# A change to a kernel

A Trainium2 kernel in Tile for eight cores. Each change is traced through the code before it is run; then its result is given, and at the end why.

## The inputs

From the reference program:

~~~python
kernel_name = 'mk_seq_postln_d1_jaxref_r8_c134c4'
~~~

The reference program's inputs, by name, type and shape, before any split over the cores:

~~~text
L0_attn_x: bfloat16 [4, 512, 256]
L0_attn_w_q: bfloat16 [256, 2048]
L0_attn_b_q: bfloat16 [2048]
L0_attn_w_down: bfloat16 [256, 64]
L0_attn_b_down: bfloat16 [64]
L0_attn_w_up: bfloat16 [64, 1024]
L0_attn_b_up: bfloat16 [1024]
L0_attn_w_o: bfloat16 [2048, 256]
L0_attn_b_o: bfloat16 [256]
L0_attn_qn_w: bfloat16 [128]
L0_attn_kn_w: bfloat16 [128]
L0_attn_gate_w: bfloat16 [16, 128, 128]
L0_attn_gate_b: bfloat16 [16, 128]
L0_ffn_w1: bfloat16 [1024, 256]
L0_ffn_b1: bfloat16 [1024]
L0_ffn_w2: bfloat16 [256, 1024]
L0_ffn_b2: bfloat16 [256]
~~~

## The kernel

This version passes the check below.

~~~python
import math
import numpy as np
import ml_dtypes
from concourse import bass, mybir
F32 = mybir.dt.float32
BF16 = mybir.dt.bfloat16
I32 = mybir.dt.int32
ACT = mybir.ActivationFunctionType
ALU = mybir.AluOpType
AX = mybir.AxisListType
H, KV, D, T, NQ, C = 16, 4, 128, 512, 256, 256
KCOL = [0, 256, 448, 576, 640]
QOFF = [0, 64, 128, 192]
def input_shard_spec():
    return {"L0_attn_x": (("core_a", "core_b"), None, None)}
def _bf(a):
    return np.ascontiguousarray(a).astype(ml_dtypes.bfloat16)
def _tables():
    pos = np.arange(T, dtype=np.float64)
    inv = 1.0 / 10000.0 ** (np.arange(0, D, 2, dtype=np.float64) / D)
    j = np.arange(D) // 2
    ang = inv[(2 * j) % 64][:, None] * pos[None, :]
    cos = np.cos(ang)
    sgn = np.where(np.arange(D) % 2 == 0, 1.0, -1.0)[:, None]
    sin = np.sin(ang) * sgn
    ktab = np.concatenate([cos, sin], 1)
    start = 2.0 ** (-2.0 ** (-(math.log2(H) - 3)))
    slopes = [start * start ** i for i in range(H)]
    i = np.arange(NQ)
    kk = np.arange(128)
    dist = 2 * i[None, :] - kk[:, None]
    alibi = np.stack([np.where(dist >= -1, np.exp(-s * np.maximum(dist, -1)), 0.0) for s in slopes], 1)
    par_tabs = []
    for par in range(2):
        q = 2 * i + par
        k = np.arange(T)
        caus = np.where(k[None, :] <= q[:, None], 0.0, -1e30)
        eye = (k[None, :] == q[:, None]).astype(np.float64)
        par_tabs.append(np.concatenate(
            [caus[:128, :256], caus[128:], eye[:128, :256], eye[128:],
             cos[:, par::2], sin[:, par::2]], 1))
    ptab = np.stack(par_tabs)
    swap = np.zeros((128, 128))
    swap[np.arange(128), np.arange(128) ^ 1] = 1.0
    msel = np.zeros((128, 128))
    mdup = np.zeros((128, 128))
    for p in range(128):
        msel[p if p < 64 else (p - 64) ^ 1, p] = 1.0
        mdup[p % 64, p] = 1.0
        mdup[64 + p % 64, p] = 1.0
    misc = np.concatenate([np.eye(128), swap, msel, mdup], 1)
    sw64 = np.arange(64) ^ 1
    ksel = np.concatenate([cos[:64], sin[sw64]], 0)
    qsel = np.stack([np.concatenate([cos[:64, par::2], sin[sw64][:, par::2]], 0) for par in range(2)])
    oneh = np.zeros((16, 16, 128))
    for a in range(16):
        oneh[a, a, :] = 1.0
    return ktab, alibi, ptab, misc, oneh, ksel, qsel
def kernel(tc, ins, outs):
    nc = tc.nc
    x = ins["L0_attn_x"]
    g = {k.replace("L0_attn_", "").replace("L0_ffn_", "f_"): v for k, v in ins.items()}
    out = outs[0]
    ktab_n, alibi_n, ptab_n, misc_n, oneh_n, ksel_n, qsel_n = _tables()
    ktab_d = nc.inline_tensor(_bf(ktab_n), name="c_ktab")
    alibi_d = nc.inline_tensor(_bf(alibi_n), name="c_alibi")
    ptab_d = nc.inline_tensor(_bf(ptab_n), name="c_ptab")
    misc_d = nc.inline_tensor(_bf(misc_n), name="c_misc")
    oneh_d = nc.inline_tensor(_bf(oneh_n), name="c_oneh")
    ksel_d = nc.inline_tensor(np.ascontiguousarray(ksel_n, dtype=np.float32), name="c_ksel")
    qsel_d = nc.inline_tensor(np.ascontiguousarray(qsel_n, dtype=np.float32), name="c_qsel")
    pid = nc.partition_id()
    par = pid % 2
    import contextlib
    es = contextlib.ExitStack()
    with es:
        cst = es.enter_context(tc.sbuf_pool(name="cst", bufs=1))
        wk = es.enter_context(tc.sbuf_pool(name="wk", bufs=2))
        pbig = es.enter_context(tc.psum_pool(name="pbig", bufs=2))
        psm = es.enter_context(tc.psum_pool(name="psm", bufs=3))
        def big(name):
            return pbig.tile([128, 4, 256], F32, name=name, tag="big")
        def sm(name, shape, dt=F32):
            return psm.tile(shape, dt, name=name, tag="sm")
        ones = cst.tile([128, 512], BF16, name="ones")
        nc.vector.memset(ones[:].bitcast(F32), float(np.array([0x3F803F80], np.uint32).view(np.float32)[0]))
        keep = psm.tile([128, 512], F32, name="sums", tag="keep", bufs=1)
        def warm(n, dst=None):
            for _ in range(n):
                nc.tensor.matmul(keep[:, 64:512] if dst is None else dst, ones[:, 0:128], ones[:, 0:448], start=True, stop=True)
        ET = mybir.EngineType
        with tc.manual_schedule(engines={ET.PE, ET.Activation, ET.Pool}):
            wqsel = cst.tile([128, 3, 128], BF16, name="wqsel")
            nc.vector.memset(wqsel[:, 2, :], 0.0)
            xt = cst.tile([128, 4, C], BF16, name="xt")
            nc.sync.dma_start(out=xt[:], in_=x[0].rearrange("(n p) c -> p n c", p=128))
            misc = cst.tile([128, 4, 128], BF16, name="misc")
            nc.scalar.dma_start(out=misc[:], in_=misc_d[:, :].rearrange("p (a b) -> p a b", a=4))
            xq = cst.tile([128, 2, C], BF16, name="xq")
            nc.gpsimd.dma_start(out=xq[:], in_=x[0].rearrange("(t p two) c -> two p t c", two=2, p=128)[bass.ds(par, 1)].squeeze(0))
            wdn = cst.tile([128, 2, 64], BF16, name="wdn")
            nc.sync.dma_start(out=wdn[:], in_=g["w_down"][:, :].rearrange("(n p) c -> p n c", p=128))
            bdn = cst.tile([64, 1], BF16, name="bdn")
            nc.scalar.dma_start(out=bdn[:], in_=g["b_down"][:].unsqueeze(1))
            wup = cst.tile([65, 1024], BF16, name="wup")
            nc.sync.dma_start(out=wup[0:64, :], in_=g["w_up"][:, :])
            nc.scalar.dma_start(out=wup[64:65, :], in_=g["b_up"][:].unsqueeze(0))
            nw = cst.tile([128, 2], BF16, name="nw")
            nc.gpsimd.dma_start(out=nw[:, 1:2], in_=g["kn_w"][:].unsqueeze(1))
            nc.gpsimd.dma_start(out=nw[:, 0:1], in_=g["qn_w"][:].unsqueeze(1))
            wq_r = g["w_q"][:, :].rearrange("(n p) c -> p n c", p=128)
            nc.sync.dma_start(out=wqsel[:, 0:2, 0:64], in_=wq_r[:, :, 0:64])
            nc.scalar.dma_start(out=wqsel[0:1, 2, 0:64], in_=g["b_q"][0:64].unsqueeze(0))
            nc.scalar.preload_act_table(ACT.Sqrt)
            kself = cst.tile([128, T], F32, name="kself")
            nc.sync.dma_start(out=kself[:], in_=ksel_d[:, :])
            qself = cst.tile([128, NQ], F32, name="qself", tag="qself")
            nc.gpsimd.dma_start(out=qself[:], in_=qsel_d[bass.ds(par, 1), :, :].squeeze(0))
            ptab = cst.tile([128, 2048], BF16, name="ptab")
            nc.gpsimd.dma_start(out=ptab[:, 0:768], in_=ptab_d[bass.ds(par, 1), :, 0:768].squeeze(0))
            wq = cst.tile([128, 2, 2048], BF16, name="wq", tag="wq")
            bq = cst.tile([128, 2048], BF16, name="bq", tag="bq")
            nc.vector.memset(bq[:].bitcast(F32), 0.0)
            nc.sync.dma_start(out=wq[:, :, 0:512], in_=wq_r[:, :, 0:512])
            nc.sync.dma_start(out=bq[0:1, :], in_=g["b_q"][:].unsqueeze(0))
            ktab = cst.tile([128, 2, T], BF16, name="ktab")
            nc.sync.dma_start(out=ktab[:], in_=ktab_d[:, :].rearrange("p (a b) -> p a b", a=2))
            for c4 in range(1, 4):
                nc.sync.dma_start(out=wq[:, :, c4 * 512:(c4 + 1) * 512], in_=wq_r[:, :, c4 * 512:(c4 + 1) * 512])
            nc.gpsimd.dma_start(out=ptab[:, 768:2048], in_=ptab_d[bass.ds(par, 1), :, 768:2048].squeeze(0))
            oneh = cst.tile([16, 16, 128], BF16, name="oneh")
            nc.sync.dma_start(out=oneh[:], in_=oneh_d[:, :, :])
            w1 = cst.tile([128, 8, C], BF16, name="w1")
            w2 = cst.tile([128, 2, 1024], BF16, name="w2")
            alibi = cst.tile([128, H, 256], BF16, name="alibi", tag="alibi")
            gw = cst.tile([128, H, D], BF16, name="gw")
            wo = cst.tile([128, H, C], BF16, name="wo")
            gbr = cst.tile([16, 128], BF16, name="gbr")
            rows = cst.tile([128, 1536], BF16, name="rows")
            def late_loads():
                nc.vector.memset(w1[0:1, 0, 0:1], 0.0)
                nc.sync.dma_start(out=w1[:], in_=g["f_w1"][:, :].rearrange("(n p) c -> p n c", p=128))
                nc.sync.dma_start(out=w2[:], in_=g["f_w2"][:, :].rearrange("(n p) c -> p n c", p=128))
                nc.sync.dma_start(out=alibi[:], in_=alibi_d[:, :, :])
                nc.sync.dma_start(out=gw[:], in_=g["gate_w"][:, :, :].rearrange("h d e -> d h e"))
                nc.sync.dma_start(out=gbr[:], in_=g["gate_b"][:, :])
                nc.sync.dma_start(out=wo[:], in_=g["w_o"][:, :].rearrange("(h p) c -> p h c", p=128))
                nc.sync.dma_start(out=rows[0:1, 0:1024], in_=g["f_b1"][:].unsqueeze(0))
                nc.sync.dma_start(out=rows[0:1, 1024:1280], in_=g["f_b2"][:].unsqueeze(0))
                nc.sync.dma_start(out=rows[0:1, 1280:1536], in_=g["b_o"][:].unsqueeze(0))
            ident = misc[:, 0, :]
            swap = misc[:, 1, :]
            cb = cst.tile([128, 4], F32, name="cb")
            nc.vector.memset(cb[:, 0:1], -30.0)
            nc.vector.memset(cb[:, 1:2], 1e-6)
            nc.vector.memset(cb[:, 2:3], 1e-5)
            neg30, eps6, eps5, junk = cb[:, 0:1], cb[:, 1:2], cb[:, 2:3], cb[:, 3:4]
            onesf = cst.tile([128, 128], F32, name="onesf")
            nc.vector.memset(onesf[:], 1.0)
            lat = cst.tile([65, T], BF16, name="lat")
            nc.vector.memset(lat[64:65, :], 1.0)
            v1 = cst.tile([128, 4, KV, 129], BF16, name="v1")
            nc.gpsimd.memset(v1[:, :, :, 128:129], 1.0)
            def touch(func, dep):
                nc.scalar.activation(junk, dep, func, scale=0.0)
            def swapped(dst, src):
                d = dst.rearrange("p (j two) -> p j two", two=2)
                v = src.rearrange("p (j two) -> p j two", two=2)
                nc.gpsimd.tensor_copy(out=d[:, :, 0], in_=v[:, :, 1])
                nc.gpsimd.tensor_copy(out=d[:, :, 1], in_=v[:, :, 0])
            wsel = cst.tile([65, 128], BF16, name="wsel")
            nc.gpsimd.tensor_copy(out=wsel[:, 0:64], in_=wup[:, 0:64])
            swapped(wsel[:, 64:128], wup[:, 0:64])
            mdupf = cst.tile([128, 128], F32, name="mdupf")
            nc.gpsimd.tensor_copy(out=mdupf[:], in_=misc[:, 3, :])
            for c in range(3):
                swapped(wqsel[:, c, 64:128], wqsel[:, c, 0:64])
            nc.gpsimd.memset(rows[:].bitcast(F32), 0.0)
            warm(8)
            xT = cst.tile([128, 2, T], BF16, name="xT")
            xTp = sm("xTp", [128, 2, T], BF16)
            for c in range(2):
                for n in range(4):
                    nc.tensor.transpose(xTp[:, c, n * 128:(n + 1) * 128], xt[:, n, c * 128:(c + 1) * 128], ident)
                nc.vector.tensor_copy(out=xT[:, c, :], in_=xTp[:, c, :])
            warm(2)
            lat_lo = cst.tile([64, T], BF16, name="lat_lo")
            latp = sm("latp", [64, T])
            for c in range(2):
                nc.tensor.matmul(latp[:], wdn[:, c, :], xT[:, c, :], start=(c == 0), stop=(c == 1))
            nc.vector.tensor_scalar(lat[0:64, :], latp[:], bdn[:], None, ALU.add)
            nc.vector.scalar_tensor_tensor(lat_lo[:], latp[:], bdn[:], lat[0:64, :], ALU.add, ALU.subtract)
            xqT = cst.tile([128, 2, NQ], BF16, name="xqT")
            xqTp = sm("xqTp", [128, 2, NQ], BF16)
            for n in range(2):
                for c in range(2):
                    nc.tensor.transpose(xqTp[:, c, n * 128:(n + 1) * 128], xq[:, n, c * 128:(c + 1) * 128], ident)
            nc.vector.tensor_copy(out=xqT[:], in_=xqTp[:])
            idf = cst.tile([128, 128], F32, name="idf")
            nc.vector.tensor_copy(out=idf[:], in_=ident)
            krr = cst.tile([128, KV, 2, T], BF16, name="krr")
            kw = cst.tile([128, 2, T], BF16, name="kw", tag="kw")
            ssk = cst.tile([128, 16], F32, name="ssk")
            rks = cst.tile([128, 16], F32, name="rks")
            rk = cst.tile([128, 16], F32, name="rk")
            ssq = keep[:, 0:32].rearrange("p (a b) -> p a b", a=2)
            sskp = keep[:, 32:48]
            nwsp = keep[:, 48:50]
            ksb = cst.tile([128, KV, T], BF16, name="ksb", tag="ksb")
            ksq = {}
            def k_sq(kv):
                q = wk.tile([128, T], BF16, name="sqk", bufs=4)
                if kv == 0:
                    nc.scalar.activation(q[:], kp01v[:, 0:512], ACT.Square)
                else:
                    nc.gpsimd.tensor_tensor(q[:], ksb[:, kv, :], ksb[:, kv, :], ALU.mult)
                ksq[kv] = q
            def k_sumsq(kv):
                for K in range(4):
                    nc.tensor.matmul(sskp[:, kv * 4 + K:kv * 4 + K + 1], ksq[kv][:, K * 128:(K + 1) * 128], ones[:, 0:1], start=True, stop=True)
            def k_norm(kvs):
                sl = slice(kvs[0] * 4, kvs[-1] * 4 + 4)
                nc.scalar.activation(ssk[:, sl], sskp[:, sl], ACT.Sqrt, bias=eps6, scale=1.0 / D)
                nc.vector.reciprocal(rk[:, sl], ssk[:, sl])
                nc.vector.tensor_scalar(rks[:, sl], rk[:, sl], 1.0 / (30.0 * math.sqrt(D)), None, ALU.mult)
            kb = {}
            def k_tab(kv):
                b1 = wk.tile([128, T], BF16, name="kb1", bufs=4)
                b2 = wk.tile([128, T], BF16, name="kb2", bufs=4)
                nc.gpsimd.tensor_tensor(b1[:], ksb[:, kv, :], kw[:, 0, :], ALU.mult)
                nc.gpsimd.tensor_tensor(b2[:], ksb[:, kv, :], kw[:, 1, :], ALU.mult)
                kb[kv] = (b1, b2)
            def k_rope(kv):
                b1, b2 = kb[kv]
                for j, (u, w) in enumerate([(b1, b2), (b2, b1)]):
                    r1 = sm("r1", [128, T])
                    nc.tensor.matmul(r1[:], ident, u[:], start=True, stop=False)
                    nc.tensor.matmul(r1[:], swap, w[:], start=False, stop=True)
                    if kv < 4:
                        nc.scalar.copy(krr[:, kv, j, :], r1[:])
                    else:
                        nc.vector.tensor_copy(out=krr[:, kv, j, :], in_=r1[:])
            qsa = cst.tile([128, 16, NQ], BF16, name="qsa", tag="qsa")
            qss = [qsa[:, 4 * i:4 * i + 4, :] for i in range(4)]
            qps, sqs = {}, {}
            def q_mm(kv):
                qp = big("qp")
                for h in range(4):
                    hc = slice((kv * 4 + h) * 128, (kv * 4 + h + 1) * 128)
                    for c in range(2):
                        nc.tensor.matmul(qp[:, h, :], wq[:, c, hc], xqT[:, c, :], start=(c == 0), stop=False)
                    nc.tensor.matmul(qp[:, h, :], bq[:, hc], ones[:, 0:256], start=False, stop=True)
                qps[kv] = qp
            def q_out(kv):
                nc.scalar.copy(qss[kv], qps[kv][:])
            def q_sq(kv):
                sq = wk.tile([128, 4, NQ], BF16, name="sq")
                nc.vector.tensor_tensor(sq[:], qss[kv], qss[kv], ALU.mult)
                sqs[kv] = sq
            def q_sumsq(kv):
                for h in range(4):
                    for t in range(2):
                        hh = kv * 4 + h
                        nc.tensor.matmul(ssq[:, t, hh:hh + 1], sqs[kv][:, h, t * 128:(t + 1) * 128], ones[:, 0:1], start=True, stop=True)
            rqTs = []
            def q_rms(half):
                sd = wk.tile([128, 2, 8], F32, name="sdq")
                nc.scalar.activation(sd[:], ssq[:, :, half * 8:half * 8 + 8], ACT.Sqrt, bias=eps6, scale=1.0 / D)
                rq = wk.tile([128, 2, 8], F32, name="rq")
                nc.vector.reciprocal(rq[:], sd[:])
                return rq
            def q_rT(rq):
                rqT = wk.tile([8, 256], BF16, name="rqT")
                rqTp = sm("rqTp", [8, 256])
                for t in range(2):
                    nc.tensor.transpose(rqTp[:, t * 128:(t + 1) * 128], rq[:, t, :], idf[:])
                nc.vector.tensor_copy(out=rqT[:], in_=rqTp[:])
                rqTs.append(rqT)
            def v_proj(K):
                vp = sm("vp", [128, 4, 128])
                nc.tensor.matmul(vp[:], lat[:, K * 128:(K + 1) * 128], wup[:, 512:1024], start=True, stop=True)
                nc.scalar.copy(v1[:, K, :, 0:128], vp[:])
            warm(1)
            kzp = sm("kzp", [128, T])
            nc.tensor.matmul(kzp[:], wsel[:], lat[:], start=True, stop=False)
            kp23 = big("kp23")
            kp23v = kp23[:].rearrange("p a b -> p (a b)")
            for kv in (2, 3):
                nc.tensor.matmul(kp23v[:, (kv - 2) * 512:(kv - 1) * 512], wup[:, kv * 128:(kv + 1) * 128], lat[:], start=True, stop=True)
            v_proj(0)
            nc.tensor.matmul(kzp[:], wsel[0:64, :], lat_lo[:], start=False, stop=True)
            kp01 = big("kp01")
            kp01v = kp01[:].rearrange("p a b -> p (a b)")
            nc.tensor.matmul(kp01v[:, 0:512], wup[:, 0:128], lat[:], start=True, stop=False)
            nc.tensor.matmul(kp01v[:, 0:512], wup[0:64, 0:128], lat_lo[:], start=False, stop=True)
            nc.tensor.matmul(kp01v[:, 512:1024], wup[:, 128:256], lat[:], start=True, stop=True)
            nc.tensor.matmul(nwsp, misc[:, 2, :], nw[:], start=True, stop=True)
            q0p = sm("q0p", [128, NQ])
            for c in range(2):
                nc.tensor.matmul(q0p[:], wqsel[:, c, :], xqT[:, c, :], start=(c == 0), stop=False)
            nc.tensor.matmul(q0p[:], wqsel[:, 2, :], ones[:, 0:256], start=False, stop=True)
            nc.scalar.copy(ksb[:, 2:4, :].rearrange("p a b -> p (a b)"), kp23v)
            v_proj(1)
            k_sq(0)
            nc.scalar.copy(ksb[:, 0:2, :].rearrange("p a b -> p (a b)"), kp01v)
            nws = cst.tile([128, 2], F32, name="nws")
            nc.vector.tensor_copy(out=nws[:], in_=nwsp)
            zq = cst.tile([128, NQ], F32, name="zq")
            nc.vector.scalar_tensor_tensor(zq[:], q0p[:], nws[:, 0:1], qself[:], ALU.mult, ALU.mult)
            kz = cst.tile([128, T], F32, name="kz")
            nc.vector.scalar_tensor_tensor(kz[:], kzp[:], nws[:, 1:2], kself[:], ALU.mult, ALU.mult)
            q_mm(0)
            k_sq(2)
            k_sq(3)
            k_sumsq(0)
            k_norm([0])
            qrp = sm("qrp", [128, NQ])
            nc.tensor.matmul(qrp[:], mdupf[:], zq[:], start=True, stop=True)
            rkd = wk.tile([128, 4, 128], F32, name="rkd", bufs=1)
            nc.vector.tensor_tensor(rkd[:], idf[:].unsqueeze(1).to_broadcast([128, 4, 128]), rk[:, 0:4].unsqueeze(2).to_broadcast([128, 4, 128]), ALU.mult)
            qrd = cst.tile([128, NQ], F32, name="qrd")
            nc.vector.tensor_copy(out=qrd[:], in_=qrp[:])
            nc.vector.tensor_scalar(kw[:], ktab[:], nw[:, 1:2], None, ALU.mult)
            late_loads()
            sel = []
            W = [256, 512]
            CO = [0, 256]
            rb0 = cst.tile([128, T], F32, name="rb0")
            def sel_rb():
                rb0p = sm("rb0p", [128, T])
                nc.tensor.matmul(rb0p[:], onesf[:], rkd[:].rearrange("p a b -> p (a b)"), start=True, stop=True)
                nc.scalar.copy(rb0[:], rb0p[:])
            def sel_scores():
                spb = big("spb")
                for t in range(2):
                    w = W[t]
                    sp = spb[:, 2 * t:2 * t + 2, :].rearrange("p a b -> p (a b)")[:, 0:w]
                    nc.tensor.matmul(sp, qrd[:, t * 128:(t + 1) * 128], kz[:, 0:w], start=True, stop=False)
                    nc.tensor.matmul(sp, ident, ptab[:, CO[t]:CO[t] + w], start=False, stop=True)
                for t in range(2):
                    w = W[t]
                    s = cst.tile([128, w], F32, name=f"s_{t}")
                    nc.vector.tensor_tensor(s[:], spb[:, 2 * t:2 * t + 2, :].rearrange("p a b -> p (a b)")[:, 0:w], rb0[:, 0:w], ALU.mult)
                    sel.append(s)
            work = [cst.tile([128, W[t]], F32, name=f"work_{t}") for t in range(2)]
            m8 = [cst.tile([128, 8], F32, name=f"m8_{t}") for t in range(2)]
            def topk_steps():
                for r in range(8):
                    for t in range(2):
                        nc.vector.max(m8[t][:], (sel[t] if r == 0 else work[t])[:])
                    yield
                    if r < 7:
                        for t in range(2):
                            nc.vector.match_replace(work[t][:], m8[t][:], (sel[t] if r == 0 else work[t])[:], -3e38)
                        yield
            tk = topk_steps()
            def topk(n):
                for _ in range(n):
                    next(tk, None)
            sab = cst.tile([128, 4], F32, name="sab")
            wthr = cst.tile([128, 2, 2], F32, name="wthr")
            def w_abs(wi, c):
                w = [w1, w2][wi]
                neg = wk.tile([128, 1024], BF16, name="wabs", bufs=1)
                nc.scalar.activation(neg[:], w[:].rearrange("p a b -> p (a b)")[:, c * 1024:(c + 1) * 1024], ACT.Abs, accum_out=sab[:, wi * 2 + c:wi * 2 + c + 1])
            q_out(0)
            q_sq(0)
            k_tab(0)
            k_sq(1)
            q_mm(1)
            q_out(1)
            q_sq(1)
            k_tab(1)
            k_tab(2)
            k_tab(3)
            q_mm(2)
            q_out(2)
            q_sq(2)
            q_sumsq(0)
            q_mm(3)
            q_sumsq(1)
            rq01 = q_rms(0)
            k_sumsq(2)
            k_sumsq(3)
            k_sumsq(1)
            k_norm([1, 2, 3])
            q_out(3)
            q_sq(3)
            qw = cst.tile([128, 2, NQ], BF16, name="qw")
            nc.vector.tensor_scalar(qw[:], ptab[:, 1536:2048].rearrange("p (a b) -> p a b", a=2), nw[:, 0:1], None, ALU.mult)
            q_rT(rq01)
            q_sumsq(2)
            sel_rb()
            v_proj(2)
            aa, es_, ths, rbs, qns = {}, {}, {}, {}, {}
            def q_bcast(kv):
                rbs[kv] = []
                for hp in range(2):
                    rbp = sm("rbp", [128, 2, NQ])
                    for h in range(2):
                        nc.tensor.matmul(rbp[:, h, :], oneh[0:8, kv % 2 * 4 + hp * 2 + h, :], rqTs[kv // 2][:], start=True, stop=True)
                    rbs[kv].append(rbp)
            def q_norm(kv):
                qn = wk.tile([128, 4, NQ], BF16, name="qn")
                for hp in range(2):
                    nc.vector.tensor_tensor(qn[:, hp * 2:hp * 2 + 2, :], rbs[kv][hp][:], qss[kv][:, hp * 2:hp * 2 + 2, :], ALU.mult)
                a1 = wk.tile([128, 4, NQ], BF16, name="a1", bufs=4)
                a2 = wk.tile([128, 4, NQ], BF16, name="a2", bufs=4)
                nc.vector.tensor_tensor(a1[:], qn[:], qw[:, 0:1, :].to_broadcast([128, 4, NQ]), ALU.mult)
                (nc.gpsimd if kv == 1 else nc.vector).tensor_tensor(a2[:], qn[:], qw[:, 1:2, :].to_broadcast([128, 4, NQ]), ALU.mult)
                aa[kv] = (a1, a2)
            def score(kv, part):
                a1, a2 = aa[kv]
                if part == 0 and kv not in es_:
                    es_[kv] = wk.tile([128, 4, 640], BF16, name="e", bufs=4)
                scp = big("scp")
                flat = scp[:].rearrange("p a b -> p (a b)")
                views = {}
                for K in [(0,), (1,), (2, 3)][part]:
                    n = 256 - 64 * K
                    if K < 2:
                        view = scp[:, :, 0:n]
                    else:
                        view = flat[:, (K - 2) * 512:(K - 2) * 512 + 4 * n].rearrange("p (h q) -> p h q", h=4)
                    for j, a in enumerate([a1, a2]):
                        hs = 2 if K < 2 else 4
                        for hp in range(0, 4, hs):
                            nc.tensor.matmul(view[:, hp:hp + hs, :], krr[:, kv, j, K * 128:(K + 1) * 128], a[:, hp:hp + hs, QOFF[K]:], start=(j == 0), stop=(j == 1))
                    views[K] = view
                for K, view in views.items():
                    nc.scalar.activation(es_[kv][:, :, KCOL[K]:KCOL[K + 1]], view, ACT.Tanh, scale=rks[:, kv * 4 + K:kv * 4 + K + 1])
            def expo(kv):
                e = es_[kv]
                for c0, c1 in [(0, 256), (256, 640)]:
                    nc.scalar.activation(e[:, :, c0:c1], e[:, :, c0:c1], ACT.Exp, bias=neg30, scale=30.0)
            def weigh(kv, eng=None):
                e = es_[kv]
                for K in range(4):
                    n = 256 - 64 * K
                    (nc.gpsimd if eng is None or (eng == "split" and K == 0) else nc.vector).tensor_tensor(e[:, :, KCOL[K]:KCOL[K + 1]], e[:, :, KCOL[K]:KCOL[K + 1]], alibi[:, kv * 4:kv * 4 + 4, 0:n], ALU.mult)
            maskT = cst.tile([128, 640], BF16, name="maskT")
            mb = maskT[:].unsqueeze(1).to_broadcast([128, 4, 640])
            terns = {}
            def w_thr():
                sabp = sm("sabp", [128, 4])
                nc.tensor.matmul(sabp[:], onesf[:], sab[:], start=True, stop=True)
                nc.vector.tensor_reduce(wthr[:, 1, :], sabp[:].rearrange("p (a b) -> p a b", a=2), AX.X, ALU.add)
                nc.vector.tensor_scalar(wthr[:, 0, :], wthr[:, 1, :], 0.5 / (1024 * 256), 0.5e-8, ALU.mult, ALU.max)
                nc.vector.tensor_scalar(wthr[:, 1, :], wthr[:, 0, :], -1.0, None, ALU.mult)
            def w_tern(wi):
                wf = [w1, w2][wi][:].rearrange("p a b -> p (a b)")
                neg = wk.tile([128, 2048], BF16, name="wneg", bufs=2)
                nc.vector.tensor_scalar(neg[:], wf, wthr[:, 1, wi:wi + 1], None, ALU.is_lt)
                nc.vector.tensor_scalar(wf, wf, wthr[:, 0, wi:wi + 1], None, ALU.is_gt)
                (nc.gpsimd if wi == 0 else nc.vector).tensor_tensor(wf, wf, neg[:], ALU.subtract)
                terns[wi] = wf
            def w_trans(wi, half):
                tern = terns[wi]
                tp = sm("wtp", [128, 1024], BF16)
                for b in range(8):
                    if wi == 0:
                        blk = tern[:, b * 256 + half * 128:b * 256 + half * 128 + 128]
                    else:
                        fb = half * 4 + b // 2
                        eh = b % 2
                        blk = tern[:, eh * 1024 + fb * 128:eh * 1024 + fb * 128 + 128]
                    nc.tensor.transpose(tp[:, b * 128:(b + 1) * 128], blk, ident)
                if (wi, half) == (1, 0):
                    nc.vector.tensor_copy(out=wT[wi][:, half * 1024:(half + 1) * 1024], in_=tp[:])
                else:
                    nc.scalar.copy(wT[wi][:, half * 1024:(half + 1) * 1024], tp[:])
            def mask():
                mTp = sm("mTp", [128, 768], BF16)
                mq = []
                for t in range(2):
                    thr = cst.tile([128, 1], F32, name=f"thr_{t}")
                    nc.vector.tensor_scalar(thr[:], m8[t][:, 7:8], -1e20, None, ALU.max)
                    mq.append(thr)
                for t in range(2):
                    m = cst.tile([128, W[t]], BF16, name=f"mq_{t}")
                    nc.vector.scalar_tensor_tensor(m[:], sel[t][:], mq[t][:], ptab[:, 768 + CO[t]:768 + CO[t] + W[t]], ALU.is_ge, ALU.max)
                    mq[t] = m
                for mcol, (t, K) in enumerate([(0, 0), (1, 0), (0, 1), (1, 1), (1, 2), (1, 3)]):
                    nc.tensor.transpose(mTp[:, mcol * 128:(mcol + 1) * 128], mq[t][:, K * 128:(K + 1) * 128], ident)
                nc.vector.tensor_copy(out=maskT[:, 0:256], in_=mTp[:, 0:256])
                nc.vector.tensor_copy(out=maskT[:, 256:576], in_=mTp[:, 320:640])
                nc.vector.tensor_copy(out=maskT[:, 576:640], in_=mTp[:, 704:768])
            yrs, yns, yTs, gps, gts, ygs, dens = {}, {}, {}, {}, {}, {}, {}
            rdA = cst.tile([128, KV, 8], F32, name="rdA")
            den = {}
            def a_mask(kv, eng=None):
                (eng or nc.vector).tensor_tensor(es_[kv][:], es_[kv][:], mb, ALU.mult)
            def a_av(kv):
                p = es_[kv]
                yp = big("yp")
                ya = yp[:].rearrange("p (t a) b -> p t (a b)", t=2)[:, :, 0:387].rearrange("p t (h d) -> p t h d", h=3)
                yb = sm("yb", [128, 2, 129])
                for half in range(2):
                    for t in range(2):
                        for h in range(4):
                            for K in [range(1 + 2 * t), [1 + 2 * t]][half]:
                                q0 = max(QOFF[K], t * 128)
                                c0 = KCOL[K] + q0 - QOFF[K]
                                m = t * 128 + 128 - q0
                                dst = ya[128 - m:, t, h, :] if h < 3 else yb[128 - m:, t, :]
                                nc.tensor.matmul(dst, p[:, h, c0:c0 + m], v1[:, K, kv, :], start=(K == 0 and (h == 0 or (h == 3 and t == 0))), stop=(half == 1), skip_group_check=True)
                yrs[kv] = (ya, yb[:])
            def a_norm(kv):
                ya, yb = yrs[kv]
                rd = rdA[:, kv, :].rearrange("p (t h) -> p t h", t=2)
                nc.vector.reciprocal(rd[:, :, 0:3], ya[:, :, :, 128])
                nc.vector.reciprocal(rd[:, :, 3], yb[:, :, 128])
                yn = wk.tile([128, 2, 4, 128], BF16, name="yn")
                nc.vector.tensor_tensor(yn[:, :, 0:3, :], ya[:, :, :, 0:128], rd[:, :, 0:3].unsqueeze(3).to_broadcast([128, 2, 3, 128]), ALU.mult)
                nc.vector.tensor_tensor(yn[:, :, 3, :], yb[:, :, 0:128], rd[:, :, 3:4].to_broadcast([128, 2, 128]), ALU.mult)
                yns[kv] = yn
            def a_tr(kv):
                yTp = sm("yTp", [128, 4, 256], BF16)
                for t in range(2):
                    for h in range(4):
                        nc.tensor.transpose(yTp[:, h, t * 128:(t + 1) * 128], yns[kv][:, t, h, :], ident)
                yT = wk.tile([128, 4, 256], BF16, name="yT")
                nc.scalar.copy(yT[:], yTp[:])
                yTs[kv] = yT
            def a_gate(kv, fill=0):
                gp = big("gp")
                gt = wk.tile([128, 4, 256], BF16, name="gt", tag="sq")
                for _ in range(fill):
                    nc.tensor.matmul(gp[:, 0:2, :], ones[:, 0:128], ones[:], start=True, stop=True)
                for h in range(4):
                    nc.tensor.matmul(gp[:, h, :], gw[:, kv * 4 + h, :], yTs[kv][:, h, :], start=True, stop=True)
                for h in range(4):
                    hh = kv * 4 + h
                    nc.scalar.activation(gt[:, h, :], gp[:, h, :], ACT.Sigmoid, bias=gbT[:, hh:hh + 1])
                gts[kv] = gt
            def a_yg(kv):
                yg = wk.tile([128, 4, 256], BF16, name="yg")
                nc.vector.tensor_tensor(yg[:], gts[kv][:], yTs[kv][:], ALU.mult)
                ygs[kv] = yg
            def a_out(kv):
                for t in range(2):
                    for h in range(4):
                        nc.tensor.matmul(oacc[:, t, :], ygs[kv][:, h, t * 128:(t + 1) * 128], wo[:, kv * 4 + h, :],
                                         start=False, stop=(kv == 3 and h == 3), skip_group_check=True)
            q_bcast(0)
            q_norm(0)
            k_rope(0)
            q_sumsq(3)
            rq23 = q_rms(1)
            touch(ACT.Exp, ssk[:, 15:16])
            sel_scores()
            v_proj(3)
            score(0, 0)
            q_bcast(1)
            q_norm(1)
            score(0, 1)
            k_rope(1)
            score(0, 2)
            q_rT(rq23)
            expo(0)
            weigh(0)
            score(1, 0)
            q_bcast(2)
            q_norm(2)
            score(1, 1)
            k_rope(2)
            score(1, 2)
            expo(1)
            weigh(1)
            score(2, 0)
            q_bcast(3)
            q_norm(3)
            gbT = cst.tile([128, 16], F32, name="gbT")
            gbp = sm("gbp", [128, 16], BF16)
            nc.tensor.transpose(gbp[:], gbr[:], ident[0:16, 0:16])
            nc.vector.tensor_copy(out=gbT[:], in_=gbp[:])
            score(2, 1)
            k_rope(3)
            score(2, 2)
            expo(2)
            weigh(2)
            score(3, 0)
            warm(5)
            score(3, 1)
            warm(9)
            score(3, 2)
            warm(3)
            expo(3)
            topk(20)
            mask()
            touch(ACT.Sigmoid, es_[3][:, 3, 639:640])
            warm(5)
            oacc = psm.tile([128, 2, 256], F32, name="oacc", tag="keep", bufs=1)
            for t in range(2):
                nc.tensor.matmul(oacc[:, t, :], ident, xq[:, t, :], start=(t == 0), stop=False, skip_group_check=True)
                nc.tensor.matmul(oacc[:, t, :], ones[:, 0:128], rows[:, 1280:1536], start=False, stop=False, skip_group_check=True)
            wTa = cst.tile([128, 2, 2048], BF16, name="wTa", tag="qsa")
            wT = [wTa[:, 0, :], wTa[:, 1, :]]
            w1T = wT[0].rearrange("p (c f) -> p c f", c=2)
            w2T = wT[1].rearrange("p (f e) -> p f e", f=8)
            w_abs(0, 0)
            w_abs(0, 1)
            w_abs(1, 0)
            w_abs(1, 1)
            weigh(3)
        with tc.manual_schedule(engines={ET.PE, ET.Activation, ET.Pool, ET.DVE}):
            a_mask(0)
            a_av(0)
            a_mask(1)
            a_norm(0)
            a_av(1)
            a_mask(3, nc.gpsimd)
            a_mask(2)
            a_norm(1)
            a_tr(0)
            a_av(2)
            a_gate(0)
            a_norm(2)
            a_tr(1)
            w_thr()
            a_yg(0)
            a_av(3)
            a_gate(1)
            a_tr(2)
            a_norm(3)
            w_tern(0)
            a_yg(1)
            okc = cst.tile([128, 1], F32, name="okc")
            okb = cst.tile([128, KV, 8], F32, name="okb")
            nc.vector.tensor_scalar(okb[:], rdA[:], 1e30, None, ALU.is_le)
            nc.vector.tensor_reduce(okc[:], okb[:].rearrange("p a b -> p (a b)"), AX.X, ALU.add)
            a_out(0)
            a_gate(2)
            w_tern(1)
            a_tr(3)
            a_out(1)
            a_yg(2)
            a_gate(3)
            okp = sm("okp", [1, 1])
            nc.tensor.matmul(okp[:], okc[:], onesf[:, 0:1], start=True, stop=True)
            oki = cst.tile([1, 1], I32, name="oki")
            nc.vector.tensor_copy(out=oki[:], in_=okp[:])
            a_out(2)
            w_trans(0, 0)
            w_trans(0, 1)
            a_yg(3)
            touch(ACT.Sqrt, gts[3][:, 3, 255:256])
            w_trans(1, 0)
            a_out(3)
            mine = cst.tile([128, 512], BF16, name="mine")
            def finish():
                def ln_stats(srcs, nm, eps):
                    mv = wk.tile([128, 2, 2], F32, name=nm + "_mv")
                    for t in range(2):
                        st = wk.tile([128, 6], F32, name=nm + "_st")
                        nc.vector.bn_stats(st[:], srcs[t])
                        nc.vector.bn_aggr(mv[:, t, :], st[:])
                    sd = wk.tile([128, 2, 2], F32, name=nm + "_sd")
                    nc.scalar.activation(sd[:, 0, :], mv[:, :, 1], ACT.Sqrt, bias=eps)
                    nc.vector.reciprocal(sd[:, 1, :], sd[:, 0, :])
                    return mv, sd
                hps = []
                for half in range(2):
                    hp = big("hp")
                    hps.append(hp)
                    for f4 in range(4):
                        f = half * 4 + f4
                        nc.tensor.matmul(hp[:, f4, :], rows[:, f * 128:(f + 1) * 128], ones[:, 0:256], start=(f4 % 2 == 0), stop=False, skip_group_check=True)
                x1 = cst.tile([128, 2, 256], F32, name="x1")
                x1T = cst.tile([128, 2, 256], BF16, name="x1T")
                mv, sd = ln_stats([oacc[:, 0, :], oacc[:, 1, :]], "ln1", eps5)
                touch(ACT.Gelu, sd[:, 0, 0:1])
                w_trans(1, 1)
                fill = sm("fill", [128, 512])
                warm(3, fill[:, 0:448])
                x1Tp = sm("x1Tp", [128, 2, 256])
                for t in range(2):
                    nc.vector.tensor_scalar(x1[:, t, :], oacc[:, t, :], mv[:, t, 0:1], sd[:, 1, t:t + 1], ALU.subtract, ALU.mult)
                    for c in range(2):
                        nc.tensor.transpose(x1Tp[:, c, t * 128:(t + 1) * 128], x1[:, t, c * 128:(c + 1) * 128], idf[:])
                nc.vector.tensor_copy(out=x1T[:], in_=x1Tp[:])
                ops = [sm("op", [128, 256])]
                nc.tensor.matmul(ops[0][:], ones[:, 0:128], rows[:, 1024:1280], start=True, stop=False)
                nc.tensor.matmul(ops[0][:], idf[:], x1[:, 0, :], start=False, stop=False)
                hT = cst.tile([128, 8, 256], BF16, name="hT", tag="bq")
                for half in range(2):
                    hp = hps[half]
                    for f4 in range(4):
                        f = half * 4 + f4
                        for c in range(2):
                            nc.tensor.matmul(hp[:, f4, :], w1T[:, c, f * 128:(f + 1) * 128], x1T[:, c, :], start=False, stop=(c == 1), skip_group_check=True)
                    nc.scalar.activation(hT[:, half * 4:half * 4 + 4, :], hp[:], ACT.Gelu)
                touch(ACT.Sqrt, hT[:, 7, 255:256])
                ops.append(sm("op", [128, 256]))
                nc.tensor.matmul(ops[1][:], ones[:, 0:128], rows[:, 1024:1280], start=True, stop=False)
                nc.tensor.matmul(ops[1][:], idf[:], x1[:, 1, :], start=False, stop=False)
                for f0 in (0, 4):
                    for t in range(2):
                        for f in range(f0, f0 + 4):
                            nc.tensor.matmul(ops[t][:], hT[:, f, t * 128:(t + 1) * 128], w2T[:, f, :], start=False, stop=(f == 7))
                for t in range(2):
                    st = wk.tile([128, 6], F32, name="ln2_st")
                    mv = wk.tile([128, 2], F32, name="ln2_mv")
                    sd = wk.tile([128, 2], F32, name="ln2_sd")
                    nc.vector.bn_stats(st[:], ops[t][:])
                    nc.vector.bn_aggr(mv[:], st[:])
                    nc.scalar.activation(sd[:, 0:1], mv[:, 1:2], ACT.Sqrt, bias=eps5)
                    nc.vector.reciprocal(sd[:, 1:2], sd[:, 0:1])
                    nc.vector.tensor_scalar(mine[:, t * 256:(t + 1) * 256], ops[t][:], mv[:, 0:1], sd[:, 1:2], ALU.subtract, ALU.mult)
            safe = nc.values_load(oki[0:1, 0:1], engines=[ET.PE, ET.Activation, ET.DVE, ET.Pool], min_val=0, max_val=4096)
        with tc.If(safe == 4096, preferred_fallthrough_block=True) as cmp:
            with tc.manual_schedule(engines={ET.PE, ET.Activation, ET.Pool}):
                finish()
        with cmp.Else():
            start = 2.0 ** (-2.0 ** (-(math.log2(H) - 3)))
            dist = cst.tile([128, NQ], F32, name="dist", tag="qself")
            nc.gpsimd.iota(dist[:], pattern=[[2, NQ]], base=0, channel_multiplier=-1, allow_small_or_imprecise_dtypes=True)
            nc.vector.tensor_scalar(dist[:], dist[:], -1.0, None, ALU.max)
            pen = cst.tile([128, 640], BF16, name="pen", tag="kw")
            nc.vector.tensor_scalar(pen[:], maskT[:], -1.0, 1e30, ALU.add, ALU.mult)
            uu = cst.tile([128, 1024], F32, name="uu", tag="ksb")
            u, rmax = uu[:, 0:640], uu[:, 640:896]
            ur = cst.tile([128, 640], F32, name="ur")
            for t in range(2):
                nc.tensor.matmul(oacc[:, t, :], ident, xq[:, t, :], start=(t == 0), stop=False, skip_group_check=True)
                nc.tensor.matmul(oacc[:, t, :], ones[:, 0:128], rows[:, 1280:1536], start=False, stop=False, skip_group_check=True)
            for kv in range(KV):
                for part in range(3):
                    score(kv, part)
                e = es_[kv]
                for h in range(4):
                    slope = start * start ** (kv * 4 + h)
                    for K in range(4):
                        ks = slice(KCOL[K], KCOL[K + 1])
                        nc.vector.scalar_tensor_tensor(u[:, ks], dist[:, 0:256 - 64 * K], -slope / 30.0, e[:, h, ks], ALU.mult, ALU.add)
                    nc.vector.tensor_tensor(u[:], u[:], pen[:], ALU.add)
                    nc.gpsimd.partition_all_reduce(ur[:], u[:], 128, bass.bass_isa.ReduceOp.max)
                    nc.vector.tensor_copy(out=rmax[:], in_=ur[:, 0:NQ])
                    for K in range(1, 4):
                        nc.vector.tensor_tensor(rmax[:, QOFF[K]:], rmax[:, QOFF[K]:], ur[:, KCOL[K]:KCOL[K + 1]], ALU.max)
                    for K in range(4):
                        ks = slice(KCOL[K], KCOL[K + 1])
                        nc.vector.tensor_tensor(u[:, ks], e[:, h, ks], rmax[:, QOFF[K]:], ALU.subtract)
                    nc.scalar.activation(e[:, h, :], u[:], ACT.Exp, scale=30.0)
                weigh(kv, nc.vector)
                a_mask(kv)
                a_av(kv)
                a_norm(kv)
                a_tr(kv)
                a_gate(kv)
                a_yg(kv)
                a_out(kv)
            touch(ACT.Sqrt, gts[3][:, 3, 255:256])
            finish()
        every = [cst.tile([128, 8, 256], BF16, name=f"every{t}", tag=["wq", "alibi"][t]) for t in range(2)]
        ov = out[:, :, :].rearrange("b (t p two) c -> t p b (two c)", two=2, p=128)
        with tc.collective(replica_groups=[list(range(8))], shared_outs=[every[0][:], every[1][:]], sems=2) as cc:
            for t in range(2):
                cc.remote_dma_broadcast_einops(every[t][:], mine[:, t * 256:(t + 1) * 256], remote_sem=cc.sems[t], repeat="R p c -> S p R c")
            for t in range(2):
                cc.wait_inc(cc.sems[t], 16, acquire=[every[t][:]])
                (nc.sync if t == 0 else nc.scalar).dma_start(out=ov[t], in_=every[t][:].rearrange("p (b two) c -> p b (two c)", two=2))
~~~

## The check

Each version is built for the chip and then run in the instruction-level simulator with its race detector on. The run must end, and the outputs must be finite and agree with the reference within bounds. A version can fail by a data race, a semaphore race, a deadlock, NaN or inf, wrong values, a read of memory that it has not written, or a refusal by the build. The simulator fills memory that was never written with NaN and refuses most reads of bytes that still belong to an earlier tile. Tile gives a tile its slot at its first write; tiles of one tag take their slots in the order in which the code first writes them, while other ready work may be reordered; a deadlock over slots is found when the kernel is built.

## Change 1, to the kernel above

~~~diff
--- before.py
+++ after.py
@@ -452,7 +452,7 @@
                 neg = wk.tile([128, 2048], BF16, name="wneg", bufs=2)
                 nc.vector.tensor_scalar(neg[:], wf, wthr[:, 1, wi:wi + 1], None, ALU.is_lt)
                 nc.vector.tensor_scalar(wf, wf, wthr[:, 0, wi:wi + 1], None, ALU.is_gt)
-                (nc.gpsimd if wi == 0 else nc.vector).tensor_tensor(wf, wf, neg[:], ALU.subtract)
+                nc.gpsimd.tensor_tensor(wf, wf, neg[:], ALU.subtract)
                 terns[wi] = wf
             def w_trans(wi, half):
                 tern = terns[wi]
@@ -465,7 +465,7 @@
                         eh = b % 2
                         blk = tern[:, eh * 1024 + fb * 128:eh * 1024 + fb * 128 + 128]
                     nc.tensor.transpose(tp[:, b * 128:(b + 1) * 128], blk, ident)
-                if (wi, half) == (1, 0):
+                if wi == 1:
                     nc.vector.tensor_copy(out=wT[wi][:, half * 1024:(half + 1) * 1024], in_=tp[:])
                 else:
                     nc.scalar.copy(wT[wi][:, half * 1024:(half + 1) * 1024], tp[:])
@@ -519,8 +519,11 @@
                 for t in range(2):
                     for h in range(4):
                         nc.tensor.transpose(yTp[:, h, t * 128:(t + 1) * 128], yns[kv][:, t, h, :], ident)
-                yT = wk.tile([128, 4, 256], BF16, name="yT")
-                nc.scalar.copy(yT[:], yTp[:])
+                yT = wk.tile([128, 4, 256], BF16, name="yT", bufs=3)
+                if kv == 3:
+                    nc.vector.tensor_copy(out=yT[:], in_=yTp[:])
+                else:
+                    nc.scalar.copy(yT[:], yTp[:])
                 yTs[kv] = yT
             def a_gate(kv, fill=0):
                 gp = big("gp")
@@ -583,6 +586,7 @@
             warm(5)
             score(3, 1)
             warm(9)
+            w_abs(0, 0)
             score(3, 2)
             warm(3)
             expo(3)
@@ -598,7 +602,6 @@
             wT = [wTa[:, 0, :], wTa[:, 1, :]]
             w1T = wT[0].rearrange("p (c f) -> p c f", c=2)
             w2T = wT[1].rearrange("p (f e) -> p f e", f=8)
-            w_abs(0, 0)
             w_abs(0, 1)
             w_abs(1, 0)
             w_abs(1, 1)
@@ -613,29 +616,29 @@
             a_mask(2)
             a_norm(1)
             a_tr(0)
+            w_thr()
             a_av(2)
             a_gate(0)
+            a_tr(1)
             a_norm(2)
-            a_tr(1)
-            w_thr()
+            w_tern(0)
+            a_av(3)
+            a_tr(2)
+            a_gate(1)
             a_yg(0)
-            a_av(3)
-            a_gate(1)
-            a_tr(2)
             a_norm(3)
-            w_tern(0)
+            a_gate(2)
+            a_tr(3)
+            a_out(0)
             a_yg(1)
             okc = cst.tile([128, 1], F32, name="okc")
             okb = cst.tile([128, KV, 8], F32, name="okb")
             nc.vector.tensor_scalar(okb[:], rdA[:], 1e30, None, ALU.is_le)
             nc.vector.tensor_reduce(okc[:], okb[:].rearrange("p a b -> p (a b)"), AX.X, ALU.add)
-            a_out(0)
-            a_gate(2)
+            a_gate(3)
+            a_yg(2)
+            a_out(1)
             w_tern(1)
-            a_tr(3)
-            a_out(1)
-            a_yg(2)
-            a_gate(3)
             okp = sm("okp", [1, 1])
             nc.tensor.matmul(okp[:], okc[:], onesf[:, 0:1], start=True, stop=True)
             oki = cst.tile([1, 1], I32, name="oki")
@@ -645,7 +648,6 @@
             w_trans(0, 1)
             a_yg(3)
             touch(ACT.Sqrt, gts[3][:, 3, 255:256])
-            w_trans(1, 0)
             a_out(3)
             mine = cst.tile([128, 512], BF16, name="mine")
             def finish():
@@ -670,7 +672,6 @@
                 x1T = cst.tile([128, 2, 256], BF16, name="x1T")
                 mv, sd = ln_stats([oacc[:, 0, :], oacc[:, 1, :]], "ln1", eps5)
                 touch(ACT.Gelu, sd[:, 0, 0:1])
-                w_trans(1, 1)
                 fill = sm("fill", [128, 512])
                 warm(3, fill[:, 0:448])
                 x1Tp = sm("x1Tp", [128, 2, 256])
@@ -690,6 +691,7 @@
                         for c in range(2):
                             nc.tensor.matmul(hp[:, f4, :], w1T[:, c, f * 128:(f + 1) * 128], x1T[:, c, :], start=False, stop=(c == 1), skip_group_check=True)
                     nc.scalar.activation(hT[:, half * 4:half * 4 + 4, :], hp[:], ACT.Gelu)
+                    w_trans(1, half)
                 touch(ACT.Sqrt, hT[:, 7, 255:256])
                 ops.append(sm("op", [128, 256]))
                 nc.tensor.matmul(ops[1][:], ones[:, 0:128], rows[:, 1024:1280], start=True, stop=False)
~~~

### Trace

1. The hunks in order.
 - `w_tern`: the subtract for `wi == 1` (on `w2`, `wneg`) moves from DVE to Pool.
 - `w_trans`: both `wi == 1` copies (`wtp`, tag `sm`, into `wT[1]`) go to DVE.
 - `a_tr`: `yT` gets three buffers; the `kv == 3` copy goes to DVE.
 - `w_abs(0, 0)` moves before `score(3, 2)` (ACT, `w1`, `wabs`, `sab`).
 - Second block: `w_thr`, `w_tern`, `a_tr`, `a_gate`, `a_yg` and `a_out` change order (tags `big`, `sm`, `yn`, `yT`, `sq`, `yg`).
 - `w_trans(1, 0)` and `w_trans(1, 1)` move into the FFN loop of `finish`.

2. `nc.gpsimd.tensor_tensor(wf, wf, neg[:], ALU.subtract)`. All operands are BF16 in SBUF, so the Trainium skill's rule that GpSimd cannot touch PSUM is not met. The values are 0 or 1 and the differences -1, 0, 1, exact in BF16. `wneg` has two slots and two tiles, so neither waits. Pool order is `weigh(3)`, `a_mask(3)`, subtract 0, subtract 1; each needs only earlier DVE work. Legal and ordered.

3. `w_trans` copy on DVE: `tp` is [128, 1024] BF16, 2048 bytes, one bank. DVE may read PSUM at any dtype, and the destination is SBUF. The form was already taken for (1, 0). Closed.

4. `yT` with `bufs=3`: does SBUF still hold it? Growth is 2048 bytes per partition. The `cst` sum in bytes, with shared tags at their maximum:
 - ones to wup (ones 1024, wqsel 768, xt 2048, misc 1024, xq 1024, wdn 256, bdn 32, wup 2048): 8224.
 - nw 32, kself 2048, qself 1024, ptab 4096, wq 8192, bq 4096, ktab 2048, oneh 4096: 33856.
 - w1, w2 8192, alibi 8192, gw 4096, wo 8192, gbr 256, rows 3072: 65856.
 - cb, onesf, lat, v1, wsel, mdupf, xT, lat_lo, xqT, idf: 76928.
 - krr 8192, kw 2048, three statistics 192, ksb 4096, qsa 8192: 99648.
 - nws, zq, kz, qrd, rb0, s, work: 111968.
 - m8, sab, wthr, qw, maskT, thr, mq, rdA, gbT, okc, okb, oki, mine, x1, x1T, ur: 123040.
 The `wk` sum: sqk, kb1, kb2 12288; sq 4096; sdq, rq, rqT 1280; rkd 2048; wabs 2048; qn 4096; a1, a2 16384; e 20480; wneg 8192; yn 4096; yT 6144; yg 4096; layer-norm statistics 384: 85632. The total is 208672 bytes against about 208 KiB, 212992. It fits with roughly 4 KiB left.

5. `w_abs(0, 0)` early. `sab` and `w_abs` are defined before `q_out(0)`. `w1` is filled by `late_loads()`, issued much earlier, and Tile orders the read after the DMA. ACT then runs Tanh, Abs, Tanh; the Trainium skill's table page puts abs in every set, and the back end places loads as needed. `wabs` has one slot, and the three later calls on ACT follow in order. `sab` column 0 is written by this accumulator. Nothing on ACT waits on later ACT work.

6. `w_thr` before `a_av(2)`. Its matmul reads all of `sab`, whose four columns are written by the four `w_abs` calls in the first block. `w_tern(0)` comes after it and reads `wthr`. `wf` is overwritten in place only after both Abs reads in code order. `sabp` needs an `sm` slot: `yb0` went with `a_norm(0)`. Closed.

7. Slots in the second block, where all four engines keep code order. A deadlock needs a tile whose slot is freed by an instruction later in code order.
 - `big`: `yp0`, `yp1`; `yp2` follows `a_norm(0)`; `gp0` follows `a_norm(1)`; `yp3` follows `a_norm(2)`, which precedes `a_av(3)`; `gp1` takes `gp0`'s slot after its sigmoids; `gp2` follows `a_norm(3)`; `gp3` follows the sigmoids of `gp1`.
 - `yn`, two slots: `yn2` after `a_tr(0)`, `yn3` after `a_tr(1)`. Both come earlier.
 - `yT`, three slots: `yT3` needs `yT0` free; `a_gate(0)` and `a_yg(0)` precede `a_tr(3)`.
 - `gt`, two slots under `sq`: `gt2` needs `a_yg(0)`, before `a_gate(2)`; `gt3` needs `a_yg(1)`, before `a_gate(3)`.
 - `yg`, two slots: `yg2` needs `a_out(0)`, earlier; `yg3` needs `a_out(1)`, earlier.
 - `sm`, three slots: `yb0`, `yb1`, `yTp0`, `sabp`, `yb2`, `yTp1`, `yb3`, `yTp2`, `yTp3`, then `okp` and the two `wtp` of `w_trans(0, ·)`. At `yTp2` the live one is `yb3`, `yb2` having gone in `a_norm(2)`. At `yTp3`, `a_norm(3)` has released `yb3`.
 No backward edge.

8. Data order in that block. `a_tr(1)` reads `yn1`, written in `a_norm(1)`; `a_tr(2)` follows `a_norm(2)`; `a_tr(3)` follows `a_norm(3)`. `a_gate(k)` follows `a_tr(k)`, `a_yg(k)` follows `a_gate(k)`, `a_out(k)` follows `a_yg(k)` for all four. `okb` reads `rdA` after `a_norm(3)`. `w_trans(0, ·)` follows `w_tern(0)`. The DVE copy into `yT3` waits on PE transposes that need only `a_norm(3)`, ahead of it on DVE.

9. `finish`: who writes `wT[1]` before `w2T` is read? Trip `half=0` writes columns 0 to 1023, blocks f 0 to 3; trip `half=1` writes 1024 to 2047, f 4 to 7. Both precede the `w2T[:, f, :]` matmuls. The If and Else bodies each do this, so whichever runs fills both halves. `terns[1]` is finished by Pool in `w_tern(1)` before the branch and is not overwritten. Each half's bits land as before.

10. `sm` slots in `finish`. First writes are `fill`, `x1Tp`, `op0`, `wtp(1,0)`, `wtp(1,1)`, `op1`. Could `op1` be forced onto `op0`'s slot, which stays live until the second layer norm? A strict rotation of three would put it there and stop PE. The allocator, however, takes slots from a free pool. `wtp(1,0)` can take `fill`'s slot, `wtp(1,1)` that of `x1Tp` after the `x1T` copy, and `op1` whichever the DVE copies release. At most `op0` and two transposes are live, and those copies depend only on earlier PE work. It closes on the free pool.

11. PSUM sharing in `finish`. The transposes write their own `sm` bank, and two live tiles never share a bank, so the open groups in `hp` and `op0` keep their written-bits. Under the Trainium skill's zero-region rule only a write in the same bank could clear them.

12. Weighing: no read precedes its writer, no slot cycle appears under a free pool, SBUF fits, and the arithmetic is unchanged. The riskiest new access is `op1` taking an `sm` slot after two transposes while `op0` is live; the DVE copy in `w_trans` releases one. The forecast is that the version passes, with the SBUF margin and that slot as residual doubt.

Verdict before the run: it passes the check (chance of passing: 83 in 100).

### Result

The version passed the check.

## Why change 1 passed

A near version deadlocked:

~~~text
concourse.bass_interp.DeadlockException: Deadlock detected!
Tile every1_1885 (needed by I-1887, InstRemoteDMABroadcastHostgenTriggerAnt from kernel.py::759) is waiting for a slot of tag 'alibi' of pool 'cst' (bufs=1); all of that tag's slots are held by alibi_160.
Tile yT_960 (needed by I-961, InstTensorCopy from kernel.py::524) is waiting for a slot of tag 'yT' (without tag= or offset=, a tile's tag is its name) of pool 'wk' (bufs=2); all of that tag's slots are held by yT_876, yT_922.
If the tiles on a line above must be live at the same time, raise bufs= for their tag or give some of them another tag.
[cut]
~~~

From that version to this one:

~~~diff
--- before.py
+++ after.py
@@ -520,5 +520,5 @@
                     for h in range(4):
                         nc.tensor.transpose(yTp[:, h, t * 128:(t + 1) * 128], yns[kv][:, t, h, :], ident)
-                yT = wk.tile([128, 4, 256], BF16, name="yT")
+                yT = wk.tile([128, 4, 256], BF16, name="yT", bufs=3)
                 if kv == 3:
                     nc.vector.tensor_copy(out=yT[:], in_=yTp[:])
~~~

The place most likely to break is the destination of `a_tr(3)`. The change makes it a DVE copy, `nc.vector.tensor_copy(out=yT[:], in_=yTp[:])`, and the new order puts `a_tr(3)` ahead of `a_yg(1)`. DVE is in the second block's `manual_schedule` engine set, so it keeps code order.

`bufs=3` keeps it right. `yT` of kv 3 then takes the slot of kv 0, whose last reader, `a_yg(0)`, already stands earlier on DVE.

With two slots it needs kv 1's slot, last read by `a_yg(1)`. That multiply is behind the waiting copy on DVE, so neither can run. The near version's message agrees: `yT_960`, needed by the `InstTensorCopy` I-961 at the source line of the DVE copy, waits while `yT_876` and `yT_922` hold both slots. They are likely kv 1 and kv 2. The line about `every1_1885` and `alibi_160` is likely only a consequence further on.

Deciding rule, from code and message: a tile's slot must be released by work not queued behind its first write on the same engine. Before the change two slots sufficed, because `a_yg(1)` preceded `a_tr(3)` and the copy was on ACT.

The third slot adds 2048 bytes; the trace's total, 208672 of about 208 KiB, leaves about 4200.

On a chip. No chip run of this version is shown, and a pass in the simulator leaves that open.

The trace in hindsight. Step 7 decided it: "`yT3` needs `yT0` free; `a_gate(0)` and `a_yg(0)` precede `a_tr(3)`" is exactly what the third slot secures. One clause of step 2 is too narrow: `weigh(3)` waits on ACT's Exp in `expo(3)`, not on DVE work; that Exp is earlier too, so the step's conclusion stands. The sums in step 4 recount to 123040 plus 85632, 208672 in all. The slot sequences in step 7 and the `sm` order in step 10 also recount. The pass settles the two doubts kept in step 12, the SBUF margin and `op1` finding an `sm` slot, for the build and the simulator. Step 10 rested on Tile's free slot pool, a documented rule, not on a left-out line. Step 12 named `op1` as riskiest; the near run shows the `yT` slot count was the one that a one-number change breaks.

To carry over. When a copy moves to another in-order engine and its calls are reordered, find the last reader of the tile whose slot it will reuse, and check that this reader is not queued behind the copy on that engine; if it is, count whether `bufs` reaches back to an earlier tile.
